# A change to a kernel

A Trainium2 kernel in raw Bass. Each change is traced through the code before it is run; then its result is given, and at the end why.

## The inputs

From the reference program:

~~~python
kernel_name = 'mk_metaformer_d2_conv_nchw128_r4_c515b0'
~~~

The reference program's inputs, by name, type and shape:

~~~text
x: float32 [4, 32, 28, 28]
L0_conv_w_shift1: float32 [32, 32, 1, 1]
L0_conv_w_add1: float32 [32, 32, 1, 1]
L0_conv_bn1_gamma: float32 [32]
L0_conv_bn1_beta: float32 [32]
L0_conv_bn1_mean: float32 [32]
L0_conv_bn1_var: float32 [32]
L0_conv_w_shift2: float32 [32, 32, 3, 3]
L0_conv_w_add2: float32 [32, 32, 3, 3]
L0_conv_bn2_gamma: float32 [32]
L0_conv_bn2_beta: float32 [32]
L0_conv_bn2_mean: float32 [32]
L0_conv_bn2_var: float32 [32]
L0_ffn_ffn_w1: float32 [33, 19, 32, 128]
L0_ffn_ffn_b1: float32 [33, 19, 128]
L0_ffn_ffn_w2: float32 [33, 19, 128, 32]
L0_ffn_ffn_b2: float32 [33, 19, 32]
L0_ffn_wq: float32 [33, 19, 32, 32]
L0_ffn_wk: float32 [33, 19, 32, 32]
L0_ffn_wv: float32 [33, 19, 32, 32]
L0_ffn_wo: float32 [33, 19, 32, 32]
L0_ffn_attn_mask: bool [33, 19]
L0_ffn_ffn_mask: bool [33, 19]
L1_conv_w1: float32 [32, 32, 3, 3]
L1_conv_b1: float32 [32]
L1_conv_w2: float32 [32, 32, 3, 3]
L1_conv_b2: float32 [32]
L1_conv_s_in: float32 [1]
L1_conv_s_a1: float32 [1]
L1_conv_s_a2: float32 [1]
L1_ffn_sigma: float32 [16]
L1_ffn_phi: float32 [1024, 16]
L1_ffn_M_u: float32 [4, 3, 32, 32]
L1_ffn_M_phi_plus: float32 [4, 16, 32, 32]
L1_ffn_M_phi_minus: float32 [4, 16, 32, 32]
L1_ffn_log_weights: float32 [4]
L1_ffn_gumbel: float32 [4]
~~~

## The kernel

This version passes the check below. Parts that the changes do not touch are left out, as marked.

~~~python
from contextlib import ExitStack
import concourse.bass as bass
from concourse import mybir
F32 = mybir.dt.float32
BF16 = mybir.dt.bfloat16
I32 = mybir.dt.int32
U32 = mybir.dt.uint32
U8 = mybir.dt.uint8
ALU = mybir.AluOpType
ACT = mybir.ActivationFunctionType
AX = mybir.AxisListType
ds = bass.ds
P = 128
NIMG, C, SIDE = 4, 32, 28
T = SIDE * SIDE
QU = T // 4
HT = T // 2
HROWS = SIDE // 2
PS_ = SIDE + 2
PADF = 904
EI = 98
NB, NOPS, HID = 33, 19, 128
STEPS = (4, 8)
WARM = dict(inputs=6, means=4, squares=2, deviations=3, weights=8, scaled=4, exponentials=2, sums=2, copies=9, evictions=3, shifts=1, relus=3, values=1, further=8, rises=2, projections=2)
OPW = 1024
QT, NQ = 112, 7
NK = 16
NPH = T // 2
QC, Q0 = (4 * QT, 3 * QT), (0, 4 * QT)
PR = 4
ADDS = (5, 4)
ADDED = (0, 5, 9)
LE, LO = NPH + 127, NPH + 128
MAGIC = 12582912.0
SCALE = float(C) ** -0.5
SEGS = [(0, 49, 3), (49, 98, 2), (98, 196, 1), (196, 392, 0)]
PC = dict(g=0, be=2, mu=4, va=6, cb=8, sc=10, lw=13, gu=17, sg=21, n=25)
_c, CC = 0, {}
for _n, _w in (("bones", 128), ("vsel", 32), ("spread", 512), ("eps5", 1), ("eps6", 1), ("head", 0), ("ident", 128), ("nident", 128), ("sel1", 256), ("sel2", 256), ("corr", 128),
               ("perm", 128), ("zero", 128), ("ones", 128), ("dsel", 128), ("dmask", 1),
               ("iota", 4), ("blk4", NB), ("opw", NOPS)):
    CC[_n] = _c
    _c += _w
CC["n"] = _c
def on_scalar(c8, cg=0):
    return c8 in (1, 4, 6)
RG = 5
CQ = 8
NG = CQ + 9 * CQ
ON_ACT = [on_scalar(g % CQ) for g in range(NG)]
ACT_UPTO = [sum(ON_ACT[:g]) for g in range(NG + 1)]
DVE_UPTO = [g - a for g, a in enumerate(ACT_UPTO)]
def active_steps(e, code, step):
    def taken():
        return e.snap(code, min_val=0, max_val=4 * NB + 7)
    assert 2 + STEPS[0] * STEPS[1] >= NB
    with e.If(taken() > 0):
        step(taken())
        with e.If(taken() > 0):
            step(taken())
            with e.If(taken() > 0):
                with e.Fori(0, STEPS[0]):
                    with e.If(taken() > 0):
                        with e.Fori(0, STEPS[1]):
                            c = taken()
                            with e.If(c > 0):
                                step(c)
                            e.nop()
                    e.nop()
def build(nc, x, par, con, ws1, wa1c, wa1r, ws2, wa2c, wa2r, amt, fmt, fwa, fwb, aw,
          cw1, cw2, phe, pho, mpp, mpm, mu, out):
    with ExitStack() as ctx:
        def sb(name, shape, dt=F32):
            return ctx.enter_context(nc.sbuf_tensor(name, shape, dt))
        def sem(name):
            return ctx.enter_context(nc.semaphore(name))
        PS = ctx.enter_context(nc.psum_tensor("PS", [P, 8, 512], F32))
        X = sb("X", [P, T]); XN = sb("XN", [P, T])
        TMP = sb("TMP", [P, NIMG * PS_ * PS_])
        XC, SQ, SD, RS = (TMP[:, n * T:n * T + T] for n in range(4))
        SDC = sb("SDC", [P, QU]); RSC = sb("RSC", [P, QU]); Y1 = sb("Y1", [P, T])
        H1P = sb("H1P", [P, PADF]); S2P = sb("S2P", [P, PADF])
        Y2R = TMP[:, :].rearrange("p (b t) -> p b t", b=NIMG)
        X1 = sb("X1", [P, T]); HSUM = sb("H", [P, PS_ * SIDE]); H = HSUM[:, 0:T]
        pool_ = sb("pool_", [P, 2 * NQ * T + NK * (NPH + 1)])
        RING = pool_[:, 0:RG * NIMG * T].rearrange("p (n b t) -> p n b t", n=RG, b=NIMG)
        arena = pool_[:, 0:2 * NQ * T]
        HO = pool_[:, 2 * NQ * T:].rearrange("p (k t) -> p k t", k=NK)
        HIDT = arena[:, 0:4 * T].rearrange("p (n t) -> p n t", n=8)
        UEV = arena[:, 0:4 * T].rearrange("p (n t) -> p n t", n=8)
        HE = sb("HE", [P, NK, NPH])
        QZ = sb("QZ", [P, 4, T])
        Y1R = QZ
        PAR = sb("PAR", [P, PC["n"]]); CON = sb("CON", [P, CC["n"]])
        WS1 = sb("WS1", [P, P]); DMK = sb("DMK", [P, 1]); CORRN = sb("CORRN", [P, C])
        VSEL2 = sb("VSEL2", [P, 2, C]); SPR2 = sb("SPR2", [P, 512])
        WA1 = sb("WA1", [P, CQ]); WA1R = sb("WA1R", [P, C])
        WS2 = sb("WS2", [P, 9, P]); WA2 = sb("WA2", [P, 9 * CQ]); WA2R = sb("WA2R", [P, 9 * C])
        BN = sb("BN", [P, 24])
        AMT = sb("AMT", [P, NOPS * NB], U8); FMT = sb("FMT", [P, NOPS * NB], U8)
        AMF = HSUM[:, 0:NOPS * NB]; KEYT = sb("KEYT", [P, NOPS * NB])
        LOOK = sb("LOOK", [P, NOPS * NB]); NEXT = sb("NEXT", [P, NOPS]); CAND = sb("CAND", [P, NOPS]); MX8 = sb("MX8", [P, 8])
        KMAX = sb("KMAX", [P, 1]); PREV = sb("PREV", [P, 1])
        KINT = sb("KINT", [P, 1], I32); PINT = sb("PINT", [P, 1], I32)
        W1R = sb("W1R", [P, HID + 1]); W2S = sb("W2S", [P, C + 1])
        B2C = sb("B2C", [P, 1])
        B1S = W2S[:, C:C + 1]; B2S = W1R[:, HID:HID + 1]
        W4R = sb("W4R", [P, 4, C])
        VT = sb("VT", [P, NIMG, NQ * C])
        TOPS = sb("TOPS", [P, NQ, NIMG]); REST = sb("REST", [P, NQ, NIMG])
        MB = sb("MB", [P, NQ, P], BF16); MROW = sb("MROW", [P, T], BF16)
        IDB = sb("IDB", [P, QT], BF16); MINUS = sb("MINUS", [P, QT], BF16)
        CEN = sb("CEN", [P, P])
        XS9 = Y1
        UT = WS2[:, 0:8, :]
        KEYS = Y1; QT_ = QZ[:, 0, :]
        NUM = RS; DEN = SD
        PT = arena[:, 0:PR * NIMG * QC[0]].rearrange("p (n b t) -> p n b t", n=PR, b=NIMG)
        RISE = arena[:, 0:2 * NIMG * HT].rearrange("p (n b t) -> p n b t", n=2, b=NIMG)
        APART = arena[:, 8 * HT:9 * HT]
        ACC = arena[:, PR * NIMG * QC[0]:(PR + 1) * NIMG * QC[0]].rearrange("p (b t) -> p b t", b=NIMG)
        CW1 = sb("CW1", [P, 9 * P]); CW2 = sb("CW2", [P, 9 * P])
        CQ1 = sb("CQ1", [P, 9 * P], BF16); CQ2 = sb("CQ2", [P, 9 * P], BF16)
        XQP = H1P[:, 0:PADF // 2].bitcast(BF16); HQP = H1P[:, PADF // 2:PADF].bitcast(BF16)
        WS1N = CQ2[:, 0:2 * C].bitcast(F32)
        WS2N = CQ1[:, 0:9 * 2 * C].bitcast(F32).rearrange("p (k m) -> p k m", k=9)
        NMG = sb("NMG", [P, 1])
        WMX = sb("WMX", [P, 2]); WRW = sb("WRW", [P, 2]); QS = sb("QS", [P, 24])
        MPP = sb("MPP", [P, 4, P]); MPM = sb("MPM", [P, 4, P]); MSC = sb("MSC", [P, 4, P])
        ASEG = sb("ASEG", [P, 2, 4, P]); MUR = sb("MUR", [P, 4, 96]); MUS = sb("MUS", [P, 4, 96])
        MUL = sb("MUL", [P, 4, C]); ULAG = QZ
        WSM = sb("WSM", [P, 48]); WIX = sb("WIX", [P, 8], U32)
        UPZ = CW1[:, 0:2 + 1024]
        URV = CW2[:, 0:1024]
        def con_(name, w=None, rows=P):
            a = CC[name]
            return CON[0:rows, a:a + (w or P)]
        def par_(name, i=0, w=1):
            return PAR[:, PC[name] + i:PC[name] + i + w]
        def half(ap, h):
            return ap[:, h * HT:(h + 1) * HT]
        def quarter(ap, q):
            return ap[:, q * QU:(q + 1) * QU]
        def eighth(ap, e):
            return ap[:, e * EI:(e + 1) * EI]
        def rows(ap, h, dh=0, dw=0):
            v = ap[:, 0:PS_ * PS_].rearrange("p (a b) -> p a b", a=PS_)
            return v[:, h * HROWS + dh:h * HROWS + dh + HROWS, dw:dw + SIDE]
        def bank(b, w=HT, rows_=slice(0, P)):
            return PS[rows_, b, 0:w]
        def window(tap):
            v = Y2R.rearrange("p b (r c) -> p b r c", r=PS_)
            return v[:, :, tap // 3:tap // 3 + SIDE, tap % 3:tap % 3 + SIDE]
        def inner(b0, h, n=2):
            v = Y2R.rearrange("p b (r c) -> p b r c", r=PS_)
            return v[:, b0:b0 + n, 1 + h * HROWS:1 + h * HROWS + HROWS, 1:1 + SIDE]
        def grid(ap):
            return ap.rearrange("p (a b) -> p a b", b=SIDE)
        SEL = {True: con_("sel1", 256).rearrange("p (c m) -> p c m", c=CQ),
               False: con_("sel2", 256).rearrange("p (c m) -> p c m", c=CQ)}
        def by_image(src, n, c0=0, w=None):
            return [(slice(32 * b, 32 * b + 32), bass.AP(src.tensor, c0 + 8 * n * b, [[32 * n, 4], [n, 8], [1, w or n]])) for b in range(NIMG)]
        s = {n: sem(n) for n in (
            "sp_woke idle_src corr_in y2_first act_half wa2r_in first_half vsel_made spread_in ws_rep x_low_in x_in par_in con_in wa1_in w_a_in sum_in mask_in ws2_in cw_in strip_in mst_in "
            "cen_ready sx_cent sx_sq ln_mean ln_cent ln_sq ln_var ln_sd ln_rs ln_bc ln_out con_mean con_head "
            "bn_sd bn_ready bn_chain pads zeroed c1_done y1_ready y1_dve ring_free dve_unit act_unit adder_done "
            "h1_ready c2_done y2_ready s2_done s2_ready xs9_ready xs9_chain h2_ready x1_tmp x1_ready "
            "key_chain key_ready row_done decided "
            "ffn_wa ffn_wb att_w ffn_h1 hid_act hid_dve ffn_out ffn_h bias_kept att_proj keys_done q_done v_proj v_done "
            "sc_rise sc_done rise_out top_go st_done top_step top_split top_rows row_act row_dve exp_done acc_done den_done pv_done num_out den_out att_scaled att_wo att_h "
            "wmx_part wmx_rows wmx_row wmx_bc q_sc q_chain cq_chain cq_done x2_ready q_xin cc_done cv_relu cv_q x3_ready x3_sum "
            "wexp w_fill w_soft u_mixed w_chain sg_ready d_chain d_ready lags_in ut_done ut_act ut_dve u_plain u_done uev_act uev_dve mix_done y_ready stored"
        ).split()}
        ctx.enter_context(nc.allow_non_contiguous_dma("weights' rows are short"))
        block = ctx.enter_context(nc.Block())
        @block.sync
        def _(sp):
            sp.dma_start(half(X, 0), half(x, 0)).then_inc(s["x_in"], 16)
            for q, rows_ in by_image(par, PC["n"], 0, PC["cb"]):
                sp.dma_start(PAR[q, 0:PC["cb"]], rows_).then_inc(s["par_in"], 16)
            sp.dma_start(PAR[:, PC["cb"]:], par[:, PC["cb"]:]).then_inc(s["par_in"], 16)
# ... lines 182 to 196 left out
            sp.dma_start(FMT[0:1, :], fmt).then_inc(s["mask_in"], 16)
            sp.dma_start(HE[:, :, :], bass.AP(phe.tensor, 0, [[1, P], [LE, NK], [1, NPH]])).then_inc(s["strip_in"], 16)
            sp.dma_start(SPR2[4:P, :], con[0:P - 4, CC["spread"]:CC["spread"] + 512]).then_inc(s["spread_in"], 16)
            sp.wait_ge(s["ring_free"], NG)
            sp.dma_start(HO[:, :, :], bass.AP(pho.tensor, 0, [[1, P], [LO, NK], [1, NPH + 1]])).then_inc(s["strip_in"], 16)
            code = sp.alloc_register("sp_code"); which = sp.alloc_register("sp_which")
            raw = sp.alloc_register("sp_raw")
# ... lines 204 to 223 left out
            def step(c):
                n = sp.snap(chosen, min_val=1, max_val=NB)
                sp.wait_ge(s["decided"], n + 1)
                sp.sem_inc(s["sp_woke"], 1)
                sp.reg_add(chosen, chosen, 1)
                fetch()
            active_steps(sp, code, step)
            sp.wait_ge(s["u_plain"], 1)
            for b in range(NIMG):
                for lag in range(3):
                    sp.dma_start(ULAG[32 * lag:32 * lag + 32, b, :], UPZ[32 * b:32 * b + 32, 2 - lag:2 - lag + T]).then_inc(s["lags_in"], 16)
            sp.wait_ge(s["y_ready"], 2)
            sp.dma_start(out, Y1[:, :]).then_inc(s["stored"], 16)
            sp.wait_ge(s["stored"], 16)
        @block.gpsimd
        def _(g):
            hd = CC["head"]
            g.dma_start(CON[:, 0:QU], con[:, 0:QU]).then_inc(s["con_mean"], 16)
            g.dma_start(CON[:, QU:hd], con[:, QU:hd]).then_inc(s["con_head"], 16)
            g.dma_start(CON[:, hd:], con[:, hd:]).then_inc(s["con_in"], 16)
            g.memset(H1P[:, :], 0.0).then_inc(s["pads"], 1)
            g.memset(S2P[:, :], 0.0).then_inc(s["pads"], 1)
            g.memset(SPR2[0:4, :], 0.0).then_inc(s["spread_in"], 1)
            g.memset(VSEL2[:, :, :], 0.0).then_inc(s["vsel_made"], 1)
            g.wait_ge(s["wa1_in"], 32)
            g.tensor_copy(WS1[:, :].rearrange("p (n m) -> p n m", n=4),
                          WS1N.unsqueeze(1).to_broadcast([P, 4, C])).then_inc(s["ws_rep"], 1)
            g.wait_ge(s["con_in"], 16)
            pair = con_("corr").rearrange("p (a b c) -> p a b c", a=4, b=NIMG)[0:2 * C]
            g.tensor_tensor(CORRN[0:2 * C, :].rearrange("p (a c) -> p a c", a=4),
                            pair[:, :, 0, :], pair[:, :, 1, :], ALU.add).then_inc(s["corr_in"], 1)
            g.dma_start(MPP[:, :, :], mpp).then_inc(s["mst_in"], 16)
            g.dma_start(MPM[:, :, :], mpm).then_inc(s["mst_in"], 16)
            for b in range(NIMG):
                g.dma_start(MUR[32 * b:32 * b + 32, :, :], mu).then_inc(s["mst_in"], 16)
            g.dma_start(CW1[:, :], cw1).then_inc(s["cw_in"], 16)
            g.dma_start(CW2[:, :], cw2).then_inc(s["cw_in"], 16)
            g.wait_ge(s["ws2_in"], 256)
            for tap in range(9):
                g.tensor_copy(WS2[:, tap, :].rearrange("p (n m) -> p n m", n=4),
                              WS2N[:, tap, :].unsqueeze(1).to_broadcast([P, 4, C])).then_inc(s["ws_rep"], 1)
            g.memset(MB[:, :, :], 0.0).then_inc(s["zeroed"], 1)
            g.memset(B2C[:, :], 0.0).then_inc(s["ffn_h"], 1)
            g.memset(MINUS[:, :], -1.0).then_inc(s["zeroed"], 1)
            g.tensor_copy(IDB[:, :], con_("ident", QT)).then_inc(s["zeroed"], 1)
            g.wait_ge(s["vsel_made"], 1)
            for e in range(2):
                g.tensor_copy(VSEL2[:, e, :].rearrange("p (b j) -> p b j", b=NIMG)[:, :, 4 * e:4 * e + 4],
                              con_("vsel", C).rearrange("p (b j) -> p b j", b=NIMG)[:, :, 4 * e:4 * e + 4]).then_inc(s["vsel_made"], 1)
            g.tensor_tensor(CEN[:, :], con_("ident"), con_("bones"), ALU.subtract).then_inc(s["cen_ready"], 1)
            g.wait_ge(s["ln_out"], 2)
            edge = Y2R.rearrange("p b (r c) -> p b r c", r=PS_)
            for e in (edge[:, :, 0, :], edge[:, :, PS_ - 1, :], edge[:, :, 1:1 + SIDE, 0], edge[:, :, 1:1 + SIDE, PS_ - 1]):
                g.memset(e, 0.0).then_inc(s["pads"], 1)
            g.wait_ge(s["ring_free"], NG)
            g.memset(H1P[:, :], 0.0).then_inc(s["pads"], 1)
            g.wait_ge(s["cq_done"], 2)
            g.memset(UPZ, 0.0).then_inc(s["zeroed"], 1)
            g.memset(URV, 0.0).then_inc(s["zeroed"], 1)
        @block.scalar
        def _(a):
            def squares(m):
                for h in range(2):
                    a.wait_ge(s["sx_cent"], m * 2 + (h + 1))
                    a.activation(half(SQ, h), bank(4 + h), ACT.Square).then_inc(s["sx_sq"], 1)
            def deviations(k, eps):
                a.wait_ge(s["ln_var"], k + 1)
                w = EI if k else QU
                a.activation(SDC[:, 0:w], bank(2, w), ACT.Sqrt, bias=con_(eps, 1)).then_inc(s["ln_sd"], 1)
            def norm(k, eps):
                for h in range(2):
                    if k == 0:
                        a.wait_ge(s["ln_cent"], h + 1)
                    else:
                        a.wait_ge(s["ln_mean"], 2 * (k - k // 3) + h + 1)
                    a.activation(half(SQ, h), half(XC, h) if k == 0 else bank(h), ACT.Square).then_inc(s["ln_sq"], 1)
                deviations(k, eps)
# ... lines 301 to 305 left out
            a.activation(BN[:, 0:2], par_("va", 0, 2), ACT.Sqrt, bias=con_("eps5", 1)).then_inc(s["bn_sd"], 1)
            a.activation(WSM[:, 36:40], par_("sg", 0, 4), ACT.Sqrt).then_inc(s["sg_ready"], 1)
            a.wait_ge(s["sg_ready"], 1)
            a.activation(WSM[:, 40:44], WSM[:, 36:40], ACT.Sqrt).then_inc(s["sg_ready"], 1)
# ... lines 310 to 339 left out
            for c in range(2):
                a.activation(inner(0, 0, 4)[64 * c:64 * c + 64], PS[0:64, 0:4, 0:HT].rearrange("p b (r c) -> p b r c", r=HROWS),
                             ACT.Copy).then_inc(s["y2_ready"], 1)
            a.wait_ge(s["y2_first"], 1)
            a.activation(inner(3, 1, 1)[64:P, 0, :, :], grid(PS[64:P, 3, 0:HT]), ACT.Copy).then_inc(s["y2_ready"], 1)
            a.wait_ge(s["y2_ready"], 4)
            a.wait_ge(s["w_a_in"], 64)
            for n in range(9 * CQ):
                g = CQ + n
                if n == CQ:
                    for h in range(2):
                        a.wait_ge(s["s2_done"], h + 1)
                        a.activation(rows(S2P, h, 1, 1), grid(bank(4 + h)), ACT.Copy).then_inc(s["s2_ready"], 1)
                if n == 52:
                    a.wait_ge(s["u_mixed"], 4)
                    for lag in range(3):
                        q = slice(32 * lag, 32 * lag + 32)
                        a.activation(MUL[q, :, :], MUS[q, :, C * lag:C * lag + C], ACT.Copy).then_inc(s["d_ready"], 1)
                if n in (63, 66):
                    i = (n - 63) // 3
# ... lines 360 to 386 left out
            def step(c):
                with a.If((c & 1) > 0):
                    k = a.snap(na, min_val=0, max_val=NB)
                    for h in range(2):
                        a.wait_ge(s["att_proj"], k * 4 + (h + 3))
                        a.activation(half(QT_, h), bank(h), ACT.Copy).then_inc(s["q_done"], 1)
                    a.activation(WSM[:, 44:45], con_("eps6", 1), ACT.Exp)
                    for j in range(NQ):
# ... lines 395 to 400 left out
                    a.wait_ge(s["v_proj"], k + 1)
                    a.activation(VT[0:QT, :, :], PS[0:QT, 4:8, 0:C * NQ], ACT.Copy).then_inc(s["v_done"], 1)
                    a.wait_ge(s["top_rows"], k * 2 + 1)
                    a.activation(MROW[:, 0:QC[0]], bank(6, QC[0]), ACT.Copy).then_inc(s["row_act"], 1)
                    def sums_out(ch):
                        a.wait_ge(s["pv_done"], k * 14 + (NQ * ch + NQ))
                        a.activation(NUM[:, Q0[ch]:Q0[ch] + QC[ch]], bank(6, QC[ch]), ACT.Copy).then_inc(s["num_out"], 1)
                    for st in range(2 * NQ):
                        ch = st // NQ
                        for pair in range(2):
                            u = 2 * st + pair
                            a.wait_ge(s["st_done"], k * 28 + (u + 1))
                            if st >= PR:
                                a.wait_ge(s["pv_done"], k * 14 + (st - PR + 1))
                                was, at = (st - PR) // NQ, (st - PR) % NQ
                                if at <= ADDS[was]:
                                    a.wait_ge(s["acc_done"], k * ADDED[2] + (ADDED[was] + max(at, 1)))
                            a.activation(PT[0:QT, st % PR, 2 * pair:2 * pair + 2, 0:QC[ch]],
                                         PS[0:QT, 2 * (u % 3):2 * (u % 3) + 2, 0:QC[ch]], ACT.Exp, scale=SCALE).then_inc(s["exp_done"], 1)
# ... lines 420 to 422 left out
                    a.wait_ge(s["att_wo"], k * 2 + 1)
                    a.activation(H[:, 0:QC[0]], bank(0, QC[0]), ACT.Copy).then_inc(s["att_h"], 1)
                    a.reg_add(na, na, 1)
                with a.If((c & 2) > 0):
# ... lines 427 to 449 left out
                    a.wait_ge(s["cc_done"], 2 * i + h + 1)
                    a.activation(half(SQ, h), bank(4 + h), ACT.Relu, bias=QS[:, 10 + i:11 + i],
                                 scale=QS[:, 8 + i:9 + i]).then_inc(s["cv_relu"], 1)
            norm(3, "eps5")
            a.wait_ge(s["ut_done"], 1)
            a.activation(UT[:, 0:4, :], PS[:, 4, 0:512].rearrange("p (i m) -> p i m", i=4), ACT.Copy).then_inc(s["ut_act"], 1)
            a.wait_ge(s["zeroed"], 5)
            a.wait_ge(s["ln_out"], 8)
            a.activation(UPZ[:, 2:2 + T], URV[:, 1023:1023 - T:-1], ACT.Copy).then_inc(s["u_plain"], 1)
            for u in range(0, 64, 2):
                a.wait_ge(s["u_done"], u + 1)
                if u >= 8:
                    a.wait_ge(s["mix_done"], u // 4 - 1)
                a.activation(UEV[:, u % 8, :], bank(u % 6), ACT.Copy).then_inc(s["uev_act"], 1)
        @block.vector
        def _(v):
            nln = 0
            nb = 1
            def bl(ins):
                nonlocal nb
                nb += 1
                ins.then_inc(s["bn_chain"], 1)
                v.wait_ge(s["bn_chain"], nb)
            def batch_norm(i):
# ... lines 474 to 487 left out
                v.tensor_tensor(BN[:, 10 + i:11 + i], BN[:, 14 + i:15 + i], par_("be", i), ALU.add).then_inc(s["bn_ready"], 1)
            def norm(k, src, dst, between=None, after=None):
                for h in range(2):
                    if k == 0:
                        v.wait_ge(s["ln_mean"], h + 1)
                        v.tensor_tensor(half(XC, h), half(src, h), bank(h), ALU.subtract).then_inc(s["ln_cent"], 1)
                    elif k == 2:
                        v.wait_ge(s["sx_sq"], v.snap(chosen, min_val=1, max_val=NB + 1) * 2 + (h - 1))
                        v.tensor_copy(half(XC, h), bank(4 + h)).then_inc(s["ln_cent"], 1)
                    else:
                        v.wait_ge(s["ln_sq"], 2 * (k - k // 3) + h + 1)
                        v.tensor_copy(half(XC, h), bank(h)).then_inc(s["ln_cent"], 1)
                if between:
                    between()
                v.wait_ge(s["ln_sd"], k + 1)
                w = EI if k else QU
                v.reciprocal(RSC[:, 0:w], SDC[:, 0:w]).then_inc(s["ln_rs"], 1)
                if after:
                    after()
                for h in range(2):
                    v.wait_ge(s["ln_bc"], 2 * k + h + 1)
                    v.tensor_tensor(dst(h), half(XC, h), bank(h), ALU.mult).then_inc(s["ln_out"], 1)
            nw = 0
            def wl(ins):
                nonlocal nw
                nw += 1
                ins.then_inc(s["w_chain"], 1)
                v.wait_ge(s["w_chain"], nw)
            def gates():
                v.wait_ge(s["par_in"], 80)
                wl(v.tensor_tensor(WSM[:, 0:4], par_("lw", 0, 4), par_("gu", 0, 4), ALU.add))
                v.tensor_reduce(WSM[:, 13:14], WSM[:, 0:4], AX.X, ALU.max).then_inc(s["bn_chain"], 1)
                v.wait_ge(s["bn_chain"], 1)
                wl(v.tensor_scalar(WSM[:, 4:8], WSM[:, 0:4], WSM[:, 13:14], None, ALU.subtract))
            v.memset(XC[:, 0:QU], 0.0).then_inc(s["idle_src"], 1)
            v.memset(NMG[:, :], -MAGIC)
            v.memset(WSM[:, 16:24], -1.0).then_inc(s["w_fill"], 1)
            v.wait_ge(s["x_in"], 16)
            v.wait_ge(s["x_low_in"], 16)
# ... lines 527 to 546 left out
            v.wait_ge(s["cw_in"], 32)
            v.tensor_reduce(WMX[:, 0:1], CW1[:, :], AX.X, ALU.max, apply_absolute_value=True).then_inc(s["wmx_part"], 1)
            v.tensor_reduce(WMX[:, 1:2], CW2[:, :], AX.X, ALU.max, apply_absolute_value=True).then_inc(s["wmx_part"], 1)
            b4 = con_("blk4", NB, 1).unsqueeze(1).to_broadcast([1, NOPS, NB])
            kt = KEYT[0:1, :].rearrange("p (o b) -> p o b", o=NOPS)
            lk = LOOK[0:1, :].rearrange("p (o b) -> p o b", o=NOPS)
            def look_ahead():
                v.scalar_tensor_tensor(lk, b4, PREV[0:1, :], kt, ALU.is_lt, ALU.mult)
                v.drain()
                v.tensor_reduce(NEXT[0:1, :], lk, AX.X, ALU.max)
                v.drain()
                v.tensor_tensor(NEXT[0:1, :], NEXT[0:1, :], con_("opw", NOPS, 1), ALU.add)
                v.drain()
            def past():
                v.tensor_single_scalar(PINT[0:1, :], KINT[0:1, :], OPW - 4, ALU.bitwise_and)
                v.drain()
                v.tensor_copy(PREV[0:1, :], PINT[0:1, :])
                v.drain()
            v.wait_ge(s["wexp"], 1)
            v.wait_ge(s["w_fill"], 1)
            v.wait_ge(s["con_in"], 16)
            wl(v.reciprocal(WSM[:, 14:15], WSM[:, 12:13]))
# ... lines 569 to 573 left out
            wl(v.tensor_tensor(WSM[:, 32:36], WSM[:, 28:32], WSM[:, 16:20], ALU.subtract))
            v.tensor_tensor(WSM[:, 24:28], WSM[:, 32:36], WSM[:, 16:20], ALU.add).then_inc(s["w_soft"], 1)
            nq = 0
            def ql(ins):
                nonlocal nq
                nq += 1
                ins.then_inc(s["q_chain"], 1)
                v.wait_ge(s["q_chain"], nq)
            def widest():
                v.wait_ge(s["wmx_rows"], 1)
                v.tensor_reduce(WRW[0:1, :], PS[0:1, 0, 0:256].rearrange("p (a b) -> p a b", a=2), AX.X, ALU.max).then_inc(s["wmx_row"], 1)
            def scales():
                v.wait_ge(s["wmx_bc"], 1)
                ql(v.tensor_scalar(QS[:, 0:2], PS[:, 1, 0:2], 1.0 / 127.0, None, ALU.mult))
                v.reciprocal(QS[:, 2:4], QS[:, 0:2]).then_inc(s["q_sc"], 1)
                ql(v.reciprocal(QS[:, 4:7], par_("sc", 0, 3)))
                ql(v.tensor_tensor(QS[:, 8:10], QS[:, 0:2], par_("sc", 0, 2), ALU.mult))
                ql(v.reciprocal(QS[:, 12:14], QS[:, 8:10]))
                ql(v.tensor_tensor(QS[:, 14:16], par_("cb", 0, 2), QS[:, 12:14], ALU.mult))
# ... lines 593 to 595 left out
            def box(step):
                if step == 0:
                    v.wait_ge(s["s2_ready"], 2)
                    v.tensor_tensor(hs, y2[:, :, 0:SIDE], y2[:, :, 1:1 + SIDE], ALU.add).then_inc(s["xs9_chain"], 1)
                else:
                    v.wait_ge(s["xs9_chain"], step)
                if step == 1:
                    v.tensor_tensor(hs, hs, y2[:, :, 2:2 + SIDE], ALU.add).then_inc(s["xs9_chain"], 1)
                if step == 2:
                    v.tensor_tensor(xs, hs[:, 0:SIDE, :], hs[:, 1:1 + SIDE, :], ALU.add).then_inc(s["xs9_chain"], 1)
                if step == 3:
                    v.tensor_tensor(xs, xs, hs[:, 2:2 + SIDE, :], ALU.add).then_inc(s["xs9_ready"], 1)
            nd = 0
            def dl(ins):
                nonlocal nd
                nd += 1
                ins.then_inc(s["d_chain"], 1)
# ... lines 613 to 628 left out
            def u_mixers(i):
                v.wait_ge(s["u_mixed"], i)
                if i == 0:
                    v.tensor_scalar(MUS[:, 0, :], MUR[:, 0, :], WSM[:, 24:25], None, ALU.mult).then_inc(s["u_mixed"], 1)
                else:
                    v.scalar_tensor_tensor(MUS[:, i, :], MUR[:, i, :], WSM[:, 24 + i:25 + i], MUS[:, i - 1, :],
                                           ALU.mult, ALU.add).then_inc(s["u_mixed"], 1)
            def quantised(i, step):
                src = (CW1, CW2)[i]
                if step == 0:
                    v.wait_ge(s["q_sc"], 1)
                    v.tensor_scalar(src[:, :], src[:, :], QS[:, 2 + i:3 + i], -128.0, ALU.mult, ALU.max).then_inc(s["cq_chain"], 1)
                if step == 1:
                    v.wait_ge(s["cq_chain"], 2 * i + 1)
                    v.tensor_scalar(src[:, :], src[:, :], 127.0, MAGIC, ALU.min, ALU.add).then_inc(s["cq_chain"], 1)
            def biases():
                ql(v.tensor_scalar(QS[:, 14:16], QS[:, 14:16], -2.0 ** 31, 2.0 ** 31, ALU.max, ALU.min))
                ql(v.tensor_scalar(QS[:, 16:18], QS[:, 14:16], MAGIC, -MAGIC, ALU.add, ALU.add))
                ql(v.tensor_tensor(QS[:, 18:20], QS[:, 14:16], QS[:, 14:16], ALU.mult))
                ql(v.tensor_scalar(QS[:, 18:20], QS[:, 18:20], 2.0 ** 44, None, ALU.is_lt))
                ql(v.tensor_tensor(QS[:, 16:18], QS[:, 16:18], QS[:, 14:16], ALU.subtract))
                ql(v.tensor_tensor(QS[:, 16:18], QS[:, 16:18], QS[:, 18:20], ALU.mult))
                ql(v.tensor_tensor(QS[:, 16:18], QS[:, 16:18], QS[:, 14:16], ALU.add))
                ql(v.tensor_tensor(QS[:, 10:12], QS[:, 16:18], QS[:, 8:10], ALU.mult))
            nk = 0
            def kl(ins):
                nonlocal nk
                nk += 1
                ins.then_inc(s["key_chain"], 1)
                v.wait_ge(s["key_chain"], nk)
# ... lines 659 to 668 left out
            for n in range(9 * CQ):
# ... lines 670 to 691 left out
                if not ON_ACT[g]:
# ... lines 693 to 699 left out
                    else:
                        v.tensor_scalar(unit, window(n // CQ), WA2[:, n:n + 1], None, ALU.max).then_inc(s["dve_unit"], 1)
            kl(v.scalar_tensor_tensor(KEYT[0:1, :], KEYT[0:1, :], 2.0, AMF[0:1, :], ALU.mult, ALU.add))
            kl(v.tensor_scalar(AMF[0:1, :], KEYT[0:1, :], 0.0, None, ALU.is_gt))
# ... lines 704 to 709 left out
            for h in range(2):
                v.wait_ge(s["h2_ready"], h + 1)
                v.tensor_tensor(half(XC, h), half(SQ, h), half(XN, h), ALU.add).then_inc(s["x1_tmp"], 1)
                v.wait_ge(s["x1_tmp"], h + 1)
                v.scalar_tensor_tensor(half(X1, h), half(XC, h), 0.0, half(X, h), ALU.max, ALU.add).then_inc(s["x1_ready"], 1)
            v.wait_ge(s["x1_ready"], 2)
            norm(1, X1, lambda h: half(H, h))
            def decide(count):
                v.wait_ge(s["row_done"], count)
                row = PS[0:1, 6, 0:NOPS]
                v.tensor_reduce(KMAX[0:1, :], row, AX.X, ALU.max)
                v.drain()
                v.scalar_tensor_tensor(CAND[0:1, :], row, KMAX[0:1, :], NEXT[0:1, :], ALU.is_equal, ALU.mult)
                v.drain()
                v.tensor_reduce(KMAX[0:1, :], CAND[0:1, :], AX.X, ALU.max)
                v.drain()
                v.tensor_copy(KINT[0:1, :], KMAX[0:1, :]).then_inc(s["decided"], 1)
                v.drain()
            def residual():
                v.tensor_tensor(X[:, :], X1[:, :], H[:, :], ALU.add).then_inc(s["x2_ready"], 1)
# ... lines 730 to 737 left out
            def step(c):
                past()
                look_ahead()
                with v.If((c & 1) > 0):
# ... lines 742 to 745 left out
                    v.wait_ge(s["att_proj"], k * 4 + 2)
                    v.tensor_tensor(APART, bank(3), half(KEYS, 0), ALU.subtract).then_inc(s["keys_done"], 1)
                    v.tensor_copy(half(KEYS, 1), bank(3)).then_inc(s["keys_done"], 1)
                    for j in range(NQ):
# ... lines 750 to 767 left out
                    def added(ch, i):
                        st, w = NQ * ch + i, QC[ch]
                        v.wait_ge(s["exp_done"], k * 28 + (2 * st + 2))
                        if i > 1:
                            v.wait_ge(s["acc_done"], k * ADDED[2] + (ADDED[ch] + i - 1))
                        v.tensor_tensor(ACC[0:QT, :, 0:w], PT[0:QT, (st - 1) % PR, :, 0:w] if i == 1 else ACC[0:QT, :, 0:w],
                                        PT[0:QT, st % PR, :, 0:w], ALU.add).then_inc(s["acc_done"], 1)
# ... lines 775 to 799 left out
                        v.wait_ge(s["ffn_h1"], k * 8 + (u + 1))
                        v.tensor_scalar(HIDT[:, u, :], bank(u), B1S, 0.0, ALU.add, ALU.max).then_inc(s["hid_dve"], 1)
                    v.reg_add(nf, nf, 1)
                n = v.snap(chosen, min_val=1, max_val=NB)
                decide(n + 1)
                v.reg_add(chosen, chosen, 1)
                v.load(code, KINT[0:1, 0:1], bass_reorder=False)
                v.reg_mov(code, v.snap(code) & (OPW - 1))
            active_steps(v, code, step)
            norm(2, X, lambda h: half(XN, h))
            def hold(src, recip, low, high, tmp):
                ql(v.tensor_scalar(tmp, src, recip, low, ALU.mult, ALU.max))
                ql(v.tensor_scalar(tmp, tmp, high, MAGIC, ALU.min, ALU.add))
            v.wait_ge(s["pads"], 7)
            for h in range(2):
                v.wait_ge(s["ln_out"], 4 + h + 1)
                hold(half(XN, h), QS[:, 4:5], -128.0, 127.0, half(SD, h))
                v.tensor_scalar(rows(XQP, h, 1, 1), grid(half(SD, h)), -MAGIC, None, ALU.add).then_inc(s["q_xin"], 1)
            residual()
            for h in range(2):
                v.wait_ge(s["cv_relu"], h + 1)
                hold(half(SQ, h), QS[:, 5:6], 0.0, 255.0, half(XC, h))
                v.tensor_scalar(rows(HQP, h, 1, 1), grid(half(XC, h)), -MAGIC, None, ALU.add).then_inc(s["cv_q"], 1)
            for h in range(2):
                v.wait_ge(s["cv_relu"], 2 + h + 1)
                hold(half(SQ, h), QS[:, 6:7], 0.0, 255.0, half(SD, h))
                v.tensor_scalar(half(RS, h), half(SD, h), -MAGIC, par_("sc", 2), ALU.add, ALU.mult).then_inc(s["x3_ready"], 1)
            def summed():
                v.wait_ge(s["x3_ready"], 2)
                v.tensor_tensor(X1[:, :], X[:, :], RS[:, :], ALU.add).then_inc(s["x3_sum"], 1)
            v.wait_ge(s["zeroed"], 5)
            norm(3, X1, lambda h: URV[:, 1023 - h * HT:1023 - (h + 1) * HT:-1], None, summed)
            v.wait_ge(s["ut_done"], 2)
            v.tensor_copy(UT[:, 4:8, :], PS[:, 5, 0:512].rearrange("p (i m) -> p i m", i=4)).then_inc(s["ut_dve"], 1)
            for u in range(1, 64, 2):
                v.wait_ge(s["u_done"], u + 1)
                if u >= 8:
                    v.wait_ge(s["mix_done"], u // 4 - 1)
                v.tensor_copy(UEV[:, u % 8, :], bank(u % 6)).then_inc(s["uev_dve"], 1)
            v.wait_ge(s["x3_sum"], 1)
            x3 = X1[:, :].rearrange("p (t a) -> p t a", a=2)
            y = Y1[:, :].rearrange("p (t a) -> p t a", a=2)
            for a2 in range(2):
                v.wait_ge(s["mix_done"], 14 + 2 * a2)
                v.tensor_tensor(y[:, :, a2], x3[:, :, a2], bank(6 + a2), ALU.add).then_inc(s["y_ready"], 1)
        @block.tensor
        def _(t):
            def mm(out_, lhsT, rhs, start=True, stop=True):
                return t.matmul(out_, lhsT, rhs, start=start, stop=stop, skip_group_check=True)
            def keep_warm(n, src=CON, b=3):
                for _ in range(n):
                    mm(bank(b, QU), src[:, 0:P], src[:, 0:QU])
            def bridge(b=3):
                mm(bank(b, 1), con_("ident"), CON[:, 0:1])
            def spread(k, h, to):
                if k:
                    for e in range(4):
                        q = 2 * h + e // 2
                        by = SPR2[:, :] if e % 2 else con_("spread", 512)
                        last = mm(PS[:, to + h, EI * e:EI * e + EI], by[:, P * q:P * q + P], RSC[:, 0:EI])
                    return last
                for q in (2 * h, 2 * h + 1):
                    last = mm(PS[:, to + h, QU * (q % 2):QU * (q % 2) + QU], con_("spread", 512)[:, P * q:P * q + P], RSC[:, :])
                return last
            def norm(k, src, ready=None, summed=None):
                if k == 1:
                    t.wait_ge(s["cen_ready"], 1)
                    t.wait_ge(s["vsel_made"], 3)
                    t.wait_ge(s["spread_in"], 17)
                for h in range(2):
                    if k == 0:
                        t.wait_ge(s["x_low_in" if h else "x_in"], 16)
                    if ready:
                        t.wait_ge(s[ready], h + 1)
                    if summed:
                        last = mm(bank(h), CEN[:, :], half(summed, h), False, True)
                    else:
                        last = mm(bank(h), CEN[:, :] if k else con_("bones"), half(src, h))
                    last.then_inc(s["ln_mean"], 1)
                keep_warm(WARM["squares" if k else "means"])
                for q in range(4):
                    if q % 2 == 0:
                        t.wait_ge(s["ln_sq"], 2 * (k - k // 3) + q // 2 + 1)
                    last = variance(k, q)
                last.then_inc(s["ln_var"], 1)
                rest(k)
            def variance(k, q):
                if k:
                    for e in range(2):
                        last = mm(PS[32 * q:32 * q + 32, 2, 0:EI], VSEL2[:, e, :], eighth(SQ, 2 * q + e), e == 0, e == 1)
                    return last
                return mm(PS[32 * q:32 * q + 32, 2, 0:QU], con_("vsel", C), quarter(SQ, q))
            def rest(k):
                keep_warm(WARM["deviations"])
                if k == 0:
                    t.wait_ge(s["con_head"], 16)
                t.wait_ge(s["ln_rs"], k + 1)
                for h in range(2):
                    spread(k, h, 0).then_inc(s["ln_bc"], 1)
# ... lines 899 to 903 left out
            for h in range(2):
# ... lines 905 to 908 left out
                last.then_inc(s["c1_done"], 1)
            def group(g, fresh=False):
                first, final = g in (0, CQ), g in (CQ - 1, NG - 1)
                second = g in (1, CQ + 1)
# ... lines 913 to 975 left out
            def token_row(whole):
                mm(PS[0:1, 6, 0:32], H[:, 0:1], con_("ident", 32)).then_inc(s["row_done"], 1)
                for h in range(2):
                    mm(bank(4 + h), CEN[:, :], half(X1, h), True, False)
                    if h:
                        whole()
                    mm(bank(4 + h), CEN[:, :], half(H, h), False, True).then_inc(s["sx_cent"], 1)
# ... lines 983 to 991 left out
            def step(c):
                keep_warm(WARM["weights"])
                with t.If((c & 1) > 0):
# ... lines 995 to 1006 left out
                    def against(j, b, h):
                        q = slice(32 * b, 32 * b + 32)
                        return mm(PS[0:QT, 4 - 4 * h + b, 0:HT], QT_[q, QT * j:QT * j + QT], half(KEYS, 0)[q] if h else APART[q, :])
                    def rises(j, p):
                        if j:
                            t.wait_ge(s["rise_out"], k * 14 + (2 * j + p - 1))
                        elif p == 0:
                            t.wait_ge(s["q_done"], k * 2 + 1)
                            t.wait_ge(s["keys_done"], k * 3 + 2)
                        against(j, 2 * p, 0)
                        against(j, 2 * p + 1, 0).then_inc(s["sc_rise"], 1)
                    def values():
                        t.wait_ge(s["rise_out"], k * 14 + (2 * NQ - 1))
                        bridge(4)
                        keep_warm(WARM["rises"], b=4)
                        t.wait_ge(s["rise_out"], k * 14 + 2 * NQ)
                        bridge(6)
                        for j in range(NQ):
                            for b in range(NIMG):
                                q = slice(32 * b, 32 * b + 32)
                                last = mm(PS[0:QT, 4 + b, C * j:C * j + C], H[q, QT * j:QT * j + QT], W4R[q, 2, :])
                        last.then_inc(s["v_proj"], 1)
# ... lines 1029 to 1069 left out
                    def weigh(st):
# ... lines 1071 to 1077 left out
                        def sums(of, start, stop):
                            for b in range(NIMG):
                                last = mm(bank(7, QC[ch], slice(32 * b, 32 * b + 32)), con_("ones", C, QT), of[0:QT, b, 0:QC[ch]], start, stop)
                            return last
                        if i > ADDS[ch]:
                            sums(PT[:, st % PR, :, :], i == ADDS[ch] + 1, False)
                        if i == NQ - 1:
                            t.wait_ge(s["acc_done"], k * ADDED[2] + ADDED[ch + 1])
                            sums(ACC, False, True).then_inc(s["den_done"], 1)
                        for b in range(NIMG):
                            last = mm(bank(6, QC[ch], slice(32 * b, 32 * b + 32)), VT[0:QT, b, C * i:C * i + C],
# ... lines 1089 to 1127 left out
                if len(built) == 3:
                    keep_warm(WARM["further"])
                token_row(lambda: t.wait_ge(s["ffn_h"], f * 2 + 1))
                t.wait_ge(s["decided"], n + 1)
                t.reg_add(chosen, chosen, 1)
# ... lines 1133 to 1155 left out
            norm(3, X, "x3_ready", RS)
            def direct(a2):
                for lo, hi, sgm in SEGS:
                    for b in range(NIMG):
                        last = mm(PS[32 * b:32 * b + 32, 6 + a2, lo:hi], MUL[0:96, sgm, :],
                                  ULAG[0:96, b, a2 + 2 * lo:a2 + 2 * hi - 1:2], False, False)
                return last
            def turned(c, i):
                a0 = 1024 - 255 - c - 256 * i
                return mm(PS[:, 4 + c, P * i:P * i + P], URV[:, a0:a0 + 255:2], con_("ident"))
# ... lines 1166 to 1169 left out
            for c in range(2):
                for i in range(1, 4):
                    last = turned(c, i)
                last.then_inc(s["ut_done"], 1)
            t.wait_ge(s["strip_in"], 32)
            t.wait_ge(s["ut_act"], 1)
            def filtered(u):
                grp, b = u // 4, u % 4
                g, a2, odd = grp // 4, (grp // 2) % 2, grp % 2
                c = a2 ^ odd
                if u == 4:
                    t.wait_ge(s["ut_dve"], 1)
                if u >= 6:
                    t.wait_ge(s["uev_act" if u % 2 == 0 else "uev_dve"], (u - 6) // 2 + 1)
                for i in range(4):
                    n = NPH - P * i
                    for kk in range(4):
                        k = 4 * g + kk
                        if not odd:
                            m = HE[:, k, 0:n]
                        else:
                            m = HO[:, k, 1:1 + n] if a2 else HO[:, k, 0:n]
                        last = mm(PS[32 * kk:32 * kk + 32, u % 6, P * i:NPH], UT[:, 4 * c + i, 32 * b:32 * b + 32], m,
                                  i == 0, i == 3)
                last.then_inc(s["u_done"], 1)
            def mixed(grp):
                g, a2, odd = grp // 4, (grp // 2) % 2, grp % 2
                t.wait_ge(s["uev_act"], 2 * grp + 2)
                t.wait_ge(s["uev_dve"], 2 * grp + 2)
                for lo, hi, sgm in SEGS:
                    for b in range(4):
                        last = mm(PS[32 * b:32 * b + 32, 6 + a2, lo:hi], ASEG[:, odd, sgm, 32 * g:32 * g + 32],
                                  UEV[:, (4 * grp + b) % 8, lo:hi], grp in (0, 2) and lo == 0, False)
                last.then_inc(s["mix_done"], 1)
            for grp in range(16):
                for b in range(4):
                    filtered(4 * grp + b)
                if grp:
                    mixed(grp - 1)
                if grp == 12:
                    t.wait_ge(s["d_ready"], 3)
                    t.wait_ge(s["lags_in"], 192)
                    direct(0)
                    direct(1)
# ... lines 1214 to 1244 left out
def _diag(w):
    import numpy as np
    z = np.zeros((NIMG, C, w.shape[1], NIMG, C), w.dtype)
    for b in range(NIMG):
        z[b, :, :, b, :] = w
    return z.reshape(P, w.shape[1], P)
def _layout(i):
# ... lines 1252 to 1254 left out
    co_of_bc = np.tile(np.arange(C), NIMG)
# ... lines 1256 to 1275 left out
    def mst(m):
        return m.reshape(4, 4, 4, C, C).transpose(2, 3, 0, 1, 4).reshape(P, 4, P)
    def conv(w):
        return _diag(w.reshape(C, C, 9).transpose(1, 2, 0)).reshape(P, 9 * P)
    return {
        "x": i["x"].reshape(P, T), "par": par, "con": _constants(),
        "ws1": _diag(i["L0_conv_w_shift1"].reshape(C, 1, C).transpose(2, 1, 0)).reshape(P, P),
        "wa1c": np.tile(i["L0_conv_w_add1"].reshape(C, C).T, (NIMG, 1)),
        "wa1r": i["L0_conv_w_add1"].reshape(C, C)[co_of_r],
        "ws2": ws2r,
        "wa2c": np.tile(wa2.transpose(1, 2, 0).reshape(C, 9 * C), (NIMG, 1)),
# ... lines 1287 to 1296 left out
def kernel(**inputs):
    import numpy as np
    import concourse.bacc as bacc
    from concourse.bass_utils import run_bass_kernel_spmd
    arrays = {k: np.ascontiguousarray(v) for k, v in _layout({k: np.asarray(v) for k, v in inputs.items()}).items()}
    nc = bacc.Bacc("TRN2", target_bir_lowering=False, num_devices=1)
    args = [nc.dram_tensor(f"in_{n}", a.shape, mybir.dt.from_np(a.dtype), kind="ExternalInput").ap() for n, a in arrays.items()]
    out = nc.dram_tensor("out_y", (P, T), F32, kind="ExternalOutput").ap()
    build(nc, *args, out)
    r = run_bass_kernel_spmd(nc, [{f"in_{n}": a for n, a in arrays.items()}], core_ids=[0])
    return r.results[0]["out_y"].reshape(NIMG, C, SIDE, SIDE)
~~~

## The check

Each version is built for the chip and then run in the instruction-level simulator with its race detector on. The run must end, and the outputs must be finite and agree with the reference within bounds. A version can fail by a data race, a semaphore race, a deadlock, NaN or inf, wrong values, a read of memory that it has not written, or a refusal by the build. The simulator fills memory that was never written with NaN and refuses most reads of bytes that still belong to an earlier tile.

## Change 1, to the kernel above

~~~diff
--- before.py
+++ after.py
@@ -31,6 +31,8 @@
 ADDS = (5, 4)
 ADDED = (0, 5, 9)
 LE, LO = NPH + 127, NPH + 128
+QB, QE = 128, 136
+UW = QE + NPH
 MAGIC = 12582912.0
 SCALE = float(C) ** -0.5
 SEGS = [(0, 49, 3), (49, 98, 2), (98, 196, 1), (196, 392, 0)]
@@ -87,7 +89,9 @@
         arena = pool_[:, 0:2 * NQ * T]
         HO = pool_[:, 2 * NQ * T:].rearrange("p (k t) -> p k t", k=NK)
         HIDT = arena[:, 0:4 * T].rearrange("p (n t) -> p n t", n=8)
-        UEV = arena[:, 0:4 * T].rearrange("p (n t) -> p n t", n=8)
+        UEV = arena[:, 0:8 * UW].rearrange("p (n t) -> p n t", n=8)
+        HDE = arena[:, 8 * UW:8 * UW + NK * QB].rearrange("p (k t) -> p k t", k=NK)
+        HDO = arena[:, 8 * UW + NK * QB:8 * UW + NK * (2 * QB + 1)].rearrange("p (k t) -> p k t", k=NK)
         HE = sb("HE", [P, NK, NPH])
         QZ = sb("QZ", [P, 4, T])
         Y1R = QZ
@@ -113,6 +117,7 @@
         CEN = sb("CEN", [P, P])
         XS9 = Y1
         UT = WS2[:, 0:8, :]
+        UTD = SD[:, 0:2 * P].rearrange("p (c m) -> p c m", c=2)
         KEYS = Y1; QT_ = QZ[:, 0, :]
         NUM = RS; DEN = SD
         PT = arena[:, 0:PR * NIMG * QC[0]].rearrange("p (n b t) -> p n b t", n=PR, b=NIMG)
@@ -169,7 +174,7 @@
             "ffn_wa ffn_wb att_w ffn_h1 hid_act hid_dve ffn_out ffn_h bias_kept att_proj keys_done q_done v_proj v_done "
             "sc_rise sc_done rise_out top_go st_done top_step top_split top_rows row_act row_dve exp_done acc_done den_done pv_done num_out den_out att_scaled att_wo att_h "
             "wmx_part wmx_rows wmx_row wmx_bc q_sc q_chain cq_chain cq_done x2_ready q_xin cc_done cv_relu cv_q x3_ready x3_sum "
-            "wexp w_fill w_soft u_mixed w_chain sg_ready d_chain d_ready lags_in ut_done ut_act ut_dve u_plain u_done uev_act uev_dve mix_done y_ready stored"
+            "wexp w_fill w_soft u_mixed w_chain sg_ready d_chain d_ready lags_in ut_done ut_act ut_dve ut_diff strip_diff u_plain u_low u_done uev_act uev_sum uev_dve mix_done y_ready stored"
         ).split()}
         ctx.enter_context(nc.allow_non_contiguous_dma("weights' rows are short"))
         block = ctx.enter_context(nc.Block())
@@ -456,11 +461,11 @@
             a.wait_ge(s["zeroed"], 5)
             a.wait_ge(s["ln_out"], 8)
             a.activation(UPZ[:, 2:2 + T], URV[:, 1023:1023 - T:-1], ACT.Copy).then_inc(s["u_plain"], 1)
-            for u in range(0, 64, 2):
-                a.wait_ge(s["u_done"], u + 1)
+            for u in range(64):
+                a.wait_ge(s["u_low"], u + 1)
                 if u >= 8:
                     a.wait_ge(s["mix_done"], u // 4 - 1)
-                a.activation(UEV[:, u % 8, :], bank(u % 6), ACT.Copy).then_inc(s["uev_act"], 1)
+                a.activation(UEV[:, u % 8, 0:QE + QB], bank(2 * (u % 3), QE + QB), ACT.Copy).then_inc(s["uev_act"], 1)
         @block.vector
         def _(v):
             nln = 0
@@ -806,7 +811,18 @@
                 v.load(code, KINT[0:1, 0:1], bass_reorder=False)
                 v.reg_mov(code, v.snap(code) & (OPW - 1))
             active_steps(v, code, step)
-            norm(2, X, lambda h: half(XN, h))
+            def strip_step(g, odd):
+                k = slice(4 * g, 4 * g + 4)
+                if odd:
+                    ins = v.tensor_tensor(HDO[:, k, :], HO[:, k, QB:2 * QB + 1], HO[:, k, 0:QB + 1], ALU.subtract)
+                else:
+                    ins = v.tensor_tensor(HDE[:, k, :], HE[:, k, QB:2 * QB], HE[:, k, 0:QB], ALU.subtract)
+                ins.then_inc(s["strip_diff"], 1)
+            def first_strips():
+                v.wait_ge(s["strip_in"], 32)
+                strip_step(0, 0)
+                strip_step(0, 1)
+            norm(2, X, lambda h: half(XN, h), None, first_strips)
             def hold(src, recip, low, high, tmp):
                 ql(v.tensor_scalar(tmp, src, recip, low, ALU.mult, ALU.max))
                 ql(v.tensor_scalar(tmp, tmp, high, MAGIC, ALU.min, ALU.add))
@@ -829,13 +845,22 @@
                 v.tensor_tensor(X1[:, :], X[:, :], RS[:, :], ALU.add).then_inc(s["x3_sum"], 1)
             v.wait_ge(s["zeroed"], 5)
             norm(3, X1, lambda h: URV[:, 1023 - h * HT:1023 - (h + 1) * HT:-1], None, summed)
+            v.wait_ge(s["ut_act"], 1)
+            v.tensor_tensor(UTD[:, 0, :], UT[:, 0, :], UT[:, 1, :], ALU.subtract).then_inc(s["ut_diff"], 1)
             v.wait_ge(s["ut_done"], 2)
             v.tensor_copy(UT[:, 4:8, :], PS[:, 5, 0:512].rearrange("p (i m) -> p i m", i=4)).then_inc(s["ut_dve"], 1)
-            for u in range(1, 64, 2):
+            v.wait_ge(s["ut_dve"], 1)
+            v.tensor_tensor(UTD[:, 1, :], UT[:, 4, :], UT[:, 5, :], ALU.subtract).then_inc(s["ut_diff"], 1)
+            for u in range(64):
+                here, low = UEV[:, u % 8, :], bank(2 * (u % 3) + 1, QB + QE)
                 v.wait_ge(s["u_done"], u + 1)
-                if u >= 8:
-                    v.wait_ge(s["mix_done"], u // 4 - 1)
-                v.tensor_copy(UEV[:, u % 8, :], bank(u % 6)).then_inc(s["uev_dve"], 1)
+                v.wait_ge(s["uev_act"], u + 1)
+                v.tensor_tensor(here[:, QE + QB:QE + 2 * QB], low[:, 0:QB], here[:, 0:QB], ALU.add).then_inc(s["uev_sum"], 1)
+                v.tensor_tensor(here[:, QE + 2 * QB:UW], low[:, QB:QB + QE], here[:, 0:QE], ALU.add).then_inc(s["uev_sum"], 1)
+                v.wait_ge(s["uev_sum"], 2 * u + 1)
+                v.tensor_tensor(here[:, QE + QB:QE + 2 * QB], here[:, QE + QB:QE + 2 * QB], here[:, QE:QE + QB], ALU.add).then_inc(s["uev_dve"], 1)
+                if u % 16 in (4, 8) and u < 48:
+                    strip_step(u // 16 + 1, u % 16 // 8)
             v.wait_ge(s["x3_sum"], 1)
             x3 = X1[:, :].rearrange("p (t a) -> p t a", a=2)
             y = Y1[:, :].rearrange("p (t a) -> p t a", a=2)
@@ -1177,29 +1202,37 @@
                 grp, b = u // 4, u % 4
                 g, a2, odd = grp // 4, (grp // 2) % 2, grp % 2
                 c = a2 ^ odd
+                q = slice(32 * b, 32 * b + 32)
+                low, high = 2 * (u % 3), 2 * (u % 3) + 1
+                strips, shift = (HO, a2) if odd else (HE, 0)
+                steps = HDO if odd else HDE
+                def product(to, at, w, lhs, strip, x0, start):
+                    for kk in range(4):
+                        last = mm(PS[32 * kk:32 * kk + 32, to, at:at + w], lhs, strip[:, 4 * g + kk, x0 + shift:x0 + shift + w], start, False)
+                    return last
                 if u == 4:
                     t.wait_ge(s["ut_dve"], 1)
-                if u >= 6:
-                    t.wait_ge(s["uev_act" if u % 2 == 0 else "uev_dve"], (u - 6) // 2 + 1)
-                for i in range(4):
-                    n = NPH - P * i
-                    for kk in range(4):
-                        k = 4 * g + kk
-                        if not odd:
-                            m = HE[:, k, 0:n]
-                        else:
-                            m = HO[:, k, 1:1 + n] if a2 else HO[:, k, 0:n]
-                        last = mm(PS[32 * kk:32 * kk + 32, u % 6, P * i:NPH], UT[:, 4 * c + i, 32 * b:32 * b + 32], m,
-                                  i == 0, i == 3)
-                last.then_inc(s["u_done"], 1)
+                if u >= 3:
+                    t.wait_ge(s["uev_act"], u - 2)
+                product(low, 0, QE, UT[:, 4 * c + 1, q], strips, QB, True)
+                product(low, QE, QB, UT[:, 4 * c, q], strips, 0, False).then_inc(s["u_low"], 1)
+                if u >= 3:
+                    t.wait_ge(s["uev_sum"], 2 * (u - 2))
+                product(high, QB, QE, UT[:, 4 * c, q], strips, 2 * QB, True)
+                product(high, QB, QE, UT[:, 4 * c + 2, q], strips, 0, False)
+                product(high, 2 * QB, QE - QB, UT[:, 4 * c + 3, q], strips, 0, False)
+                if b == 0 and a2 == 0:
+                    t.wait_ge(s["strip_diff"], 2 * g + odd + 1)
+                if u in (0, 4):
+                    t.wait_ge(s["ut_diff"], u // 4 + 1)
+                product(high, 0, QB, UTD[:, c, q], steps, 0, False).then_inc(s["u_done"], 1)
             def mixed(grp):
                 g, a2, odd = grp // 4, (grp // 2) % 2, grp % 2
-                t.wait_ge(s["uev_act"], 2 * grp + 2)
-                t.wait_ge(s["uev_dve"], 2 * grp + 2)
+                t.wait_ge(s["uev_dve"], 4 * grp + 4)
                 for lo, hi, sgm in SEGS:
                     for b in range(4):
                         last = mm(PS[32 * b:32 * b + 32, 6 + a2, lo:hi], ASEG[:, odd, sgm, 32 * g:32 * g + 32],
-                                  UEV[:, (4 * grp + b) % 8, lo:hi], grp in (0, 2) and lo == 0, False)
+                                  UEV[:, (4 * grp + b) % 8, QE + lo:QE + hi], grp in (0, 2) and lo == 0, False)
                 last.then_inc(s["mix_done"], 1)
             for grp in range(16):
                 for b in range(4):
~~~

### Trace

1. Hunks in order.
   - Constants: QB=128, QE=136, UW=136+392=528.
   - Arena views: UEV becomes 8 slots of 528; HDE (16×128) and HDO (16×129) follow it.
   - UTD is two 128-column blocks in SD.
   - New semaphores: ut_diff, strip_diff, u_low, uev_sum.
   - Scalar: copies 264 columns of bank 2(u%3) for every u into UEV, after u_low.
   - Vector: strip differences in norm(2), UTD differences, three adds per u reading bank 2(u%3)+1, and further strip steps inside the loop.
   - Tensor: filtered(u) writes two banks per u with new waits; mixed reads UEV from column QE and waits on uev_dve only.

2. Space and bounds. The arena has 2*7*784 = 10976 columns. UEV ends at 4224, HDE at 6272, HDO at 4224+16*257 = 8336. Everything fits, and pool_ does not grow. SD has 784 columns and UTD takes 256. An HO read reaches at most 256+1+136 = 393, which is LO's strip width NPH+1. HE reaches 392. HDO is read to 1+128 = 129. All are inside.

3. Is the algebra right? Let M0..M3 be strip blocks of 128, 128, 128 and 8 columns. The old code gave block j as the sum of U_i M_(j-i).
   - Low bank: 0:136 = U1·strip[128:264], so U1M1 and the first 8 of U1M2. 136:264 = U0M0.
   - High bank: 128:264 = U0·strip[256:392] + U2·strip[0:136], and 256:264 also gets U3·strip[0:8]. 0:128 = (U0−U1)(M1−M0).
   - Slot columns 136:264 = U0M0 = block 0.
   - 264:392 = high[0:128] + U1M1 + U0M0 = U0M1 + U1M0 = block 1.
   - 392:520 = U0M2+U2M0+U1M1 = block 2, and 520:528 is block 3 with U1M2 added from slot columns 128:136.
   
   mixed reads QE+lo to QE+hi, so 136 to 528. The shift a2 for HO is carried into HDO, whose element t is HO[t+128]−HO[t]. The values agree.

4. Start flags. In each bank the first product has start=True, one matmul per kk, each in its own 32-partition quadrant. The Trainium skill's PSUM page says first_mm clears the written bits over the bank in the quadrants written, and later matmuls without it overwrite clear columns and add on set ones. Low 136:264 and high 0:128 are therefore overwritten, and high 128:264 accumulates. Only one start occurs per bank and quadrant per u. This closes.

5. Operand legality. Each vector add has one PSUM input and one SBUF input, and output in SBUF. The widest PSUM slice is 264 fp32, within a bank. Scalar reads 264 columns of PSUM. Legal.

6. Strip differences. first_strips waits strip_in ≥ 32. HO's DMA is issued after ring_free ≥ NG, so the old ring contents are finished too. Attention's PT and ACC readers on tensor precede the later token_row and the norm(2) chain that this engine waits on through ln_sd. In the loop, u=4 gives (1,0), u=8 gives (1,1), u=20 (2,0), u=24 (2,1), u=36 and u=40 the last two. The counts 2g+odd+1 match: u=16 waits 3, u=20 waits 4, u=52 waits 8. Unit 16 needs only vector units up to 8, so no cycle forms.

7. UTD. UTD[0] waits ut_act 1, which wrote UT 0:4. UTD[1] waits ut_dve 1. The tensor engine reads UTD[0] at u=0 after ut_diff ≥ 1 and UTD[1] at u=4 after ut_diff ≥ 2. SD's earlier users are on vector. Written before read.

8. Steady state of the loop. Take u=3: banks 0 and 1. The low write waits uev_act ≥ 1, the scalar copy of u=0. The high write waits uev_sum ≥ 2, both PSUM-reading adds of u=0. For u=63 the values are 61 and 122, matching unit 60. The third add reads only SBUF. Slot reuse: scalar at u=8 waits mix_done ≥ 1, the group of units 0..3; at u=63 it waits 14, group 13, units 52..55. mixed(grp) waits uev_dve ≥ 4grp+4, and each vector unit waited uev_act, so the dropped uev_act wait is covered. For u=8 no cycle: mixed(0) is issued after filtered(7), which needs only units up to 4. This holds.

9. First uses of each bank, where there is no reuse wait. Old map: bank u%6, so bank 4 at u=4 and bank 5 at u=5. New map: u=0 takes banks 0,1; u=1 takes 2,3; u=2 takes 4 and 5. Who still uses 4 and 5? turned(c,i) writes PS[:, 4+c]. Bank 4 is read by scalar's `a.activation(UT[:, 0:4, :], PS[:, 4, 0:512]...)`, and tensor executes `t.wait_ge(s["ut_act"], 1)` before the loop: ordered. Bank 5 is read by `v.tensor_copy(UT[:, 4:8, :], PS[:, 5, 0:512]...).then_inc(s["ut_dve"], 1)`.

10. Does anything order that read before u=2's high writes? The waits of tensor up to that point:
   - u=0: strip_diff ≥ 1, from norm(2); ut_diff ≥ 1, incremented by the UTD[0] subtraction, which stands before the bank 5 copy on vector.
   - u=1: none. `u >= 3` is false, b=1, and u is not in (0, 4).
   - u=2: none, for the same reasons.
   - `if u == 4: t.wait_ge(s["ut_dve"], 1)` comes two units later.
   
   So `product(high, QB, QE, ...)` at u=2 writes PS columns 128:264 of bank 5, in all four quadrants, while the copy of columns 0:512 may be waiting or running. u=3's uev_sum wait would imply the copy's end, but it too comes later.

11. Could a left-out line order it? Lines 1166 to 1169 stand before the final ut_done increment, and the copy itself waits ut_done ≥ 2, so a wait there on ut_dve could never be met. Every line from there to u=2 is printed. The PSUM page states that a tensor write and a vector read of one bank and quadrant need a semaphore. The first ut_diff increment is no cover for a later instruction.

12. Other first uses. Bank 1 moves from u=1 to u=0; its last norm(3) reader precedes ln_out 8, needed for the URV halves that turned reads, though part of those waits is left out. Banks 2 and 3 at u=1 held the variance and warm-up products, settled by ln_rs. No further fault appears.

13. Weighing. Algebra, sizes, legality and steady-state counts hold. Bank 5 is unordered between the vector copy and unit 2's matmuls. On a usual schedule the copy likely ends while units 0 and 1 run, so values might be right, but the missing order exists on every schedule and the race detector should report it. The forecast is a data race on PSUM bank 5.

Verdict before the run: it fails with a data race (chance of passing: 6 in 100).

### Result

The version failed with a data race.

~~~text
PsumBankConflict: PSUM bank conflict (core 0): PE WRITE(PS) and the earlier DVE READ(PS) both use PSUM bank 5, partitions 0-31, and nothing orders them: the earlier instruction is DVE instruction #297 and engine PE is only synchronized with DVE instructions through #296.
Prior Instruction I-3379 : DVE TensorCopy wait:S[ut_done]>=2 out=[dt.float32@WS2_set+512:[[1152, 128], [1, 512]]] in=[dt.float32@PS_set+2560:[[4096, 128], [1, 512]]]  update:S[ut_dve]++1
Current Instruction I-6887 :  PE Matmult out=[dt.float32@PS_set+2688:[[4096, 32], [1, 136]]] in=[dt.float32@HE_set+256:[[6272, 128], [1, 136]], dt.float32@WS2_set+64:[[1152, 128], [1, 32]]] start_tensor_calc=True stop_tensor_calc=False tile_size=(128, 32) tile_position=(0, 0) 
~~~

## Trying a fix

Step 10 found this fault: DVE #297 is the bank 5 copy that waits `ut_done` 2, and PE's write at offset 2688, bank 5 column 128, is unit 2's first high product. PE is synchronized only through #296. The `ut_dve` wait must move to unit 2.

~~~diff
--- before.py
+++ after.py
@@ -1211,5 +1211,5 @@
                         last = mm(PS[32 * kk:32 * kk + 32, to, at:at + w], lhs, strip[:, 4 * g + kk, x0 + shift:x0 + shift + w], start, False)
                     return last
-                if u == 4:
+                if u == 2:
                     t.wait_ge(s["ut_dve"], 1)
                 if u >= 3:
~~~

At unit 2 the tensor engine waits for the copy before writing bank 5. The copy needs only `ut_done` 2, issued before the loop, so no cycle forms. Unit 4 still finds `UT[:, 4:8, :]` ready, since the wait came earlier on its queue, and `ut_diff` 2 still guards `UTD[:, 1, :]`. Counts and sizes do not change. The remaining risk is a fault hidden later in the loop; the printed waits show none. Chance of passing: 90 in 100.

The patched version passed the check.

The run confirms that moving the wait to u=2 orders the bank 5 copy before unit 2's matmuls, in the simulator; the patched version was not run on a chip. The patch cures the fault and gives up only the possible overlap of unit 2's `low` products with the copy. "The copy needs only `ut_done` 2" is too narrow: on Vector, `v.wait_ge(s["ut_act"], 1)` stands before it. Tensor waits for the same count before the loop, so there is still no cycle. "The `ut_dve` wait must move to unit 2" is too strict: any place after the last `ut_done` increment and before unit 2's first `high` product would order the copy.

## Why change 1 failed

Accesses of two engines to one PSUM bank and quadrant must be ordered by semaphores, directly or through a chain of waits, by the message and the PSUM page. With `u % 6`, unit 5 was the first to rewrite bank 5, behind unit 4's `ut_dve` wait. On a chip an overlap raises PSUM_COLLISION and can give the reader wrong data. Whether the copy would still be running when u=2 begins was not run.

The trace in hindsight. The forecast was right. Steps 9 and 10 decided it, and step 11 excluded a hidden wait.

False details:
- Step 2, "LO's strip width NPH+1": LO is `NPH + 128` = 520, the DRAM stride; the 393 columns are those of HO.
- Step 6, "Unit 16 needs only vector units up to 8": its strip wait of 3 is met after unit 4, but its `uev_sum` wait is 28, which is unit 13. There is still no cycle.
- Step 7, "SD's earlier users are on vector": SD lies in TMP, which is also `Y2R`, and Scalar writes that through `inner`.
- Step 1, "three adds per u reading bank 2(u%3)+1", and step 5, "Each vector add has one PSUM input": only the first two adds of a unit read PSUM. The third reads and writes `here` alone, as step 8 says, and the strip and `UTD` subtractions read only SBUF. All of them are still legal.

Steps 6 and 12 lean partly on left-out lines (the arena's earlier readers, the waits before `turned`). The patched version, which differs from the failing one only in the wait, settles those doubts for the simulator.

To carry over. When a change renumbers which PSUM bank each loop trip writes, recompute the first trip that touches each bank and check that whatever orders that bank's previous users on other engines still stands before that trip's first access to the bank.
